# A change to a kernel

A Trainium2 kernel in raw Bass for eight cores. Each change is traced through the code before it is run; then its result is given, and at the end why.

## The inputs

From the reference program:

~~~python
kernel_name = 'mk_macaron_d1_jaxref_1024_d0da2c'
~~~

The reference program's inputs, by name, type and shape, before any split over the cores:

~~~text
L0_attn_hidden_states: float32 [8, 4096, 1024]
L0_attn_w_q: float32 [1024, 1024]
L0_attn_w_k: float32 [1024, 1024]
L0_attn_w_v: float32 [1024, 1024]
L0_attn_w_o: float32 [1024, 1024]
L0_attn_gate: float32 [1]
L0_attn_memory: float32 [1024, 1024]
L0_attn_memory_norm: float32 [1024]
L0_ffn_cn_w1: float32 [1024, 1024]
L0_ffn_cn_b1: float32 [1024]
L0_ffn_cn_w2: float32 [1024, 512]
L0_ffn_cn_b2: float32 [512]
L0_ffn_cn_w3: float32 [512, 256]
L0_ffn_cn_b3: float32 [256]
L0_ffn_cn_w4: float32 [256, 1]
L0_ffn_cn_b4: float32 [1]
L0_ffn_gc_w1: float32 [1024, 512]
L0_ffn_gc_b1: float32 [512]
L0_ffn_gc_w2: float32 [512, 256]
L0_ffn_gc_b2: float32 [256]
L0_ffn_gc_w3: float32 [256, 1]
L0_ffn_gc_b3: float32 [1]
L0_ffn_adaptive_range: float32 [1]
~~~

## The kernel

This version passes the check below. Parts that the changes do not touch are left out, as marked.

~~~python
import numpy as np
from contextlib import ExitStack
import concourse.bass as bass
import concourse.mybir as mybir
from concourse.bass_utils import run_bass_kernel_spmd
F32 = mybir.dt.float32
BF16 = mybir.dt.bfloat16
AF = mybir.ActivationFunctionType
ALU = mybir.AluOpType
AX = mybir.AxisListType
D = 1024
SEQ = 4096
DT = 8
T = 512
NB = SEQ // T
NTT = 4
LN_EPS = 1e-5
EPS = 1e-6
P_B1, P_B2, P_B3, P_GB1, P_GB2, P_MN, P_W4, P_GW3 = 0, 8, 12, 14, 18, 20, 28, 30
# ... lines 20 to 25 left out
FILL_FIRST = [(0, 0, 0), (2, 2, 5), (2, 3, 0)]
FOLD_ONLY = [(1, 1, 3), (1, 1, 3), (3, 3, 0)]
FOLD_MORE = [(3, 2, 0), (3, 2, 0), (3, 3, 0)]
VALUES = [(1, 1, 1), (1, 1, 1), (1, 1, 0)]
# ... lines 30 to 35 stand in the diff
P_SUMS = {4 * b + 7: b for b in range(2, NB - 1)}
P_LAST = 10
QK_ORDER = ["qk"] + ["kq"] * (NB - 1)
def qk_index(which, b, et):
# ... lines 40 to 42 left out
def part(table, k, place, first=0):
    first += sum(sum(f) for f in table[:k]) + sum(table[k][:place])
# ... lines 45 to 65 left out
    def up(self, key, by=1):
        self.n += by
        self.counts[key] = self.n
        return self.sem, by
    def at(self, key):
        if self.final:
            return self.sem, self.counts[key]
        return self.sem, self.counts.get(key, 1)
    def now(self):
        return self.sem, self.n
class Banks:
# ... lines 77 to 80 left out
    def take(self, key):
        self.slots[key] = (self.n % 8, self.n // 8)
        self.n += 1
        return self.slots[key]
    def at(self, key):
        if self.final:
            return self.slots[key]
        return self.slots.get(key, (0, 0))
# ... lines 89 to 92 left out
def emit(plan, final):
# ... lines 94 to 96 left out
    def din(name, shape):
        return nc.dram_tensor(name, shape, F32, kind="ExternalInput").ap()
# ... lines 99 to 115 left out
    x1_d = nc.dram_tensor("x1_d", [SEQ, D], F32, kind="Internal").ap()
    x2_d = nc.dram_tensor("x2_d", [SEQ, D], F32, kind="Internal").ap()
    top = [1152]
    def sb(name, shape, dt, off=None):
        n = int(np.prod(shape[1:])) * (4 if dt == F32 else 2)
        if off is None:
            off = top[0]
            top[0] += -(-n // 32) * 32
        return nc.alloc_sbuf_tensor_at(name, shape, dt, offset=off), off
    w1, _ = sb("w1", [128, DT, D], BF16)
    w2, _ = sb("w2", [128, DT, 512], BF16)
    w3, _ = sb("w3", [128, 4, 256], BF16)
    w4r, _ = sb("w4r", [128, 2, 128], BF16)
    gw3r, _ = sb("gw3r", [128, 2, 128], BF16)
    wq_sb, xa = sb("wq_sb", [128, DT, D], BF16)
    wk_sb, _ = sb("wk_sb", [128, DT, D], BF16)
    wvo, _ = sb("wvo", [128, DT, D], BF16)
    wmo, xa3 = sb("wmo", [128, DT, D], BF16)
    x0_ring, _ = sb("x0_ring", [128, 8, D], F32, xa + 16384)
    wv_st, _ = sb("wv_st", [128, DT, D], BF16, xa)
    wo_st, _ = sb("wo_st", [128, DT, D], BF16, xa + 16384)
    mem_st, _ = sb("mem_st", [128, DT, D], BF16, xa)
    gw1a, _ = sb("gw1a", [128, DT, 512], BF16, xa)
    gw2a, _ = sb("gw2a", [128, 4, 256], BF16, xa + 8192)
    u_x, _ = sb("u_x", [128, DT, T], BF16, xa3)
    v_x, _ = sb("v_x", [128, DT, T], BF16, xa3 + 8192)
    gw1c, _ = sb("gw1c", [128, DT, 512], BF16, xa + 16384)
    gw2c, _ = sb("gw2c", [128, 4, 256], BF16, xa + 16384 + 8192)
    s_f, sf = sb("s_f", [128, DT, D], F32)
    s_bf, sbf = sb("s_bf", [128, DT, D], BF16)
    u_a, _ = sb("u_a", [128, 2, DT, T], BF16, sf)
    v_a, _ = sb("v_a", [128, 2, DT, T], BF16, sf + 16384)
    u_c, _ = sb("u_c", [128, 2, DT, T], BF16, sf)
    v_c, _ = sb("v_c", [128, 2, DT, T], BF16, sf + 16384)
    p1_a, _ = sb("p1_a", [128, DT, T], BF16, sbf)
    h1_a, _ = sb("h1_a", [128, DT, T], BF16, sbf + 8192)
    p1_c, _ = sb("p1_c", [128, DT, T], BF16, sbf)
    h1_c, _ = sb("h1_c", [128, DT, T], BF16, sbf + 8192)
    xt, _ = sb("xt", [128, 2, DT, T], BF16)
    xr, xro = sb("xr", [128, 4, D], F32)
    xtok, _ = sb("xtok", [128, NTT, D], BF16)
    xtok_b, _ = sb("xtok_b", [128, NTT, D], BF16, xro)
    r0 = top[0]
    top[0] += 40960
    ffn = {}
    for ph in "AC":
        ffn[ph] = dict(
            w1n=sb("w1n_" + ph, [128, 4, D], BF16, r0 if ph == "A" else xa)[0],
            h2=sb("h2_" + ph, [128, 4, T], BF16, r0 + 16384)[0],
            h3=sb("h3_" + ph, [128, 2, T], BF16, r0 + 20480)[0],
            ctr=sb("ctr_" + ph, [128, 12, 32], F32, r0 + 22528)[0],
            kt=sb("kt_" + ph, [128, 2, T], F32, r0 + 32768 if ph == "A" else xa + 8192)[0],
            xs=sb("xs_" + ph, [128, 4, T], BF16, r0 + 36864 if ph == "A" else xa + 12288)[0],
            cbf=sb("cbf_" + ph, [128, T], BF16, r0 + 30720)[0],
            th=sb("th_" + ph, [128, 3, T], F32, r0 + 24576)[0])
    tq_a, _ = sb("tq_a", [128, 2, D], F32, r0 + 8192)
    tq_7, _ = sb("tq_7", [128, NTT, D], F32, sf)
# ... lines 173 to 178 stand in the diff
    sq, _ = sb("sq", [128, DT, T], BF16, r0 + 24576)
    a_t, _ = sb("a_t", [128, 1280], BF16, r0 + 32768)
    ebuf, _ = sb("ebuf", [128, 2, T], BF16, r0 + 36864)
    zmn, _ = sb("zmn", [128, DT, 2], BF16, r0 + 38912)
    A_OFF = [0, 512, 896, 1152]
    idb, _ = sb("idb", [128, 128], BF16)
    mask, _ = sb("mask", [128, T], BF16)
    onesz, _ = sb("onesz", [128, 128], BF16)
    pack, _ = sb("pack", [128, P_N], F32)
    ones32, _ = sb("ones32", [128, 128], F32, r0 + 24576)
    iota_a, _ = sb("iota_a", [128, 128], F32, r0 + 28672)
    iota_b, _ = sb("iota_b", [128, 128], F32, r0 + 29696)
    half, _ = sb("half", [128, 2], F32)
    misc, _ = sb("misc", [128, 16], F32)
    b4h, gb3h, kap, ar7 = (misc[:, i:i + 1] for i in range(4))
    tg, omg, gact, mnp = (misc[:, i:i + 1] for i in range(4, 8))
    c0 = {"A": misc[:, 8:9], "C": misc[:, 9:10]}
    gtan = {"A": misc[:, 10:11], "C": misc[:, 11:12]}
    gsig, actv = misc[:, 12:13], misc[:, 13:14]
    bnq, _ = sb("bnq", [128, 2, NTT, 4, 6], F32)
    mv, _ = sb("mv", [128, 2, NTT, 2], F32)
    st_r, _ = sb("st_r", [128, 32], F32)
    st_nm, _ = sb("st_nm", [128, 32], F32)
    st_nmr, _ = sb("st_nmr", [128, 32], F32)
    st_hr, _ = sb("st_hr", [128, 32], F32)
    st_ir, _ = sb("st_ir", [128, 32], F32, r0 + 24064)
    st_q, _ = sb("st_q", [128, 32], F32, r0 + 24192)
    st_mup, _ = sb("st_mup", [128, 32], F32, r0 + 24320)
    tmp, _ = sb("tmp", [128, 12, 4], F32)
    qsum, _ = sb("qsum", [128, NTT, 4], F32)
    ck, _ = sb("ck", [128, 3, NTT], F32, r0 + 24448)
    tk, _ = sb("tk", [128, 2, 8, NTT], F32)
    rlm, _ = sb("rlm", [128, 2, 2, NTT], F32, r0 + 35840)
    macc, _ = sb("macc", [128, DT, NB], F32)
    msum, _ = sb("msum", [128, DT], F32, r0 + 31744)
    m_bf, _ = sb("m_bf", [128, DT], BF16, r0 + 31776)
    h1g, _ = sb("h1g", [128, 4], BF16, r0 + 31808)
    h2g, _ = sb("h2g", [128, 2], BF16, r0 + 31840)
    zacc, _ = sb("zacc", [128, DT], F32, r0 + 35904)
    zf, _ = sb("zf", [128, DT], F32, r0 + 35936)
    assert top[0] <= 229344, top[0]
    ps = nc.alloc_psum_tensor("ps", [128, 8, 512], F32)
    def sem(name):
        return st.enter_context(nc.semaphore(name))
    def sig(name):
        return Signal(sem(name), plan.setdefault(name, {}), final)
    bank_full = [sem(f"bank_full{i}") for i in range(8)]
    bank_free = [sem(f"bank_free{i}") for i in range(8)]
    banks = Banks(plan.setdefault("banks", {}), final)
# ... lines 228 to 233 stand in the diff
    xn2_st = [sig(f"xn2_st{i}") for i in range(4)]
    xn3_st = [sig(f"xn3_st{i}") for i in range(4)]
    sk_st = sig("sk_st")
# ... lines 237 to 254 left out
    mul_ok = sig("mul_ok")
    pre_ok = sig("pre_ok")
    turn_ok = sig("turn_ok")
    h1_ok = sig("h1_ok")
    ctr_ok = sig("ctr_ok")
    tok_ok = sig("tok_ok")
    norm_ok = sig("norm_ok")
    x_ok = sig("x_ok")
    xs_ok = sig("xs_ok")
    tq_ok = sig("tq_ok")
    zinit_ok = sig("zinit_ok")
    msum_ok = sig("msum_ok")
    c0_ok = sig("c0_ok")
    e_ok = sig("e_ok")
# ... lines 269 to 274 stand in the diff
        return tq_7[:, tt, :] if b == NB - 1 else tq_a[:, tt % 2, :]
    def uv_buffers(ph, b):
        return ffn[ph]["u"][SLOT[ph][b]], ffn[ph]["v"][SLOT[ph][b]]
    def xtok_tile(ph, b, tt):
        return (xtok_b if ph == "P" and b % 2 == 1 else xtok)[:, tt, :]
    def xt_item(ph, b):
# ... lines 281 to 286 stand in the diff
        bk, use = banks.at(key)
        return bank_full[bk], use + 1
    def freed_at(key):
        bk, use = banks.at(key)
        return bank_free[bk], use + 1
    def tensor_program(te):
        def take(key):
            bk, use = banks.take(key)
            if use:
                te.wait_ge(bank_free[bk], use)
            return bk
        def transposes(ph, b):
            for bk2 in range(4):
# ... lines 300 to 309 left out
                i.then_inc(bank_full[bk], 1)
# ... lines 311 to 334 left out
        def layer2(ph, b, k):
            bks = [take(("L2", ph, b, k, et)) for et in range(4)]
# ... lines 337 to 347 left out
        def layer3(ph, b, k):
            bks = [take(("L3", ph, b, k, et)) for et in range(2)]
# ... lines 350 to 387 left out
        def fold_group(which, g):
            src = wv_st if which == "v" else mem_st
# ... lines 390 to 455 left out
        def memory_out(b, tt, eh):
# ... lines 457 to 466 left out
            i.then_inc(bank_full[bk], 1)
        def local_out(b, tt, eh):
# ... lines 469 to 482 left out
            i.then_inc(bank_full[bk], 1)
        def state_group(b, g):
# ... lines 485 to 492 left out
            i.then_inc(bank_full[bk], 1)
        def filler(ph, b, k, place):
            for kind, which, g in fillers(ph, b, k, place):
                if kind == "UV":
                    uv_group(ph, which, g)
                elif kind == "F":
# ... lines 499 to 501 left out
        def cycle(ph, b, k):
            layer2(ph, b, k)
            filler(ph, b, k, 0)
            layer3(ph, b, k)
# ... lines 506 to 511 stand in the diff
                  start=True, stop=True).then_inc(bank_full[bk], 1)
        transposes("P", 0)
        token_sums("P", 0)
# ... lines 515 to 563 left out
                    state_group(b, g)
        for g in range(NG):
            uv_group("C", 0, g)
            if g == 11:
# ... lines 568 to 576 stand in the diff
            if ph == "A" and b > 0:
                s.wait_ge(*xn2_st[tt].at(b - 1))
            elif ph == "A":
                s.wait_ge(*xn1_st[tt].at(4 * (NB - 2) + tt))
                s.wait_ge(*full_at(("M", "P", NB - 2)))
            elif ph == "B":
                s.wait_ge(*(xn3_st[tt].at(b - 1) if b > 0 else xn2_st[tt].at(NB - 1)))
                if b > 0 and tt == 0:
                    s.wait_ge(*full_at(("M", "B", b - 1)))
            elif b >= 2:
                s.wait_ge(*full_at(("M", "P", b - 2)))
                if b >= 4:
                    s.wait_ge(*xn1_st[i % 8].at(i - 8))
            if ph == "P":
                s.wait_ge(*x0_ld[i % 8].at(i))
                s.wait_ge(*stat_ok.at(i // 2))
                src, scale, bias = x0_ring[:, i % 8, :], st_r[:, i:i + 1], st_nmr[:, i:i + 1]
            elif ph == "A":
                s.wait_ge(*norm_ok.at(b))
                s.wait_ge(*x_ok.at((ph, i)))
                src, scale, bias = (xr[:, tt, :], tk[:, b % 2, 5, tt:tt + 1],
                                    tk[:, b % 2, 6, tt:tt + 1])
            else:
                s.wait_ge(*nrm_ok.at((b, tt)))
                src, scale, bias = xr[:, tt, :], st_r[:, i:i + 1], st_nmr[:, i:i + 1]
            s.activation(out=xtok_tile(ph, b, tt), in_=src, func=AF.Identity, scale=scale,
                         bias=bias).then_inc(*xn_ok.up((ph, b, tt)))
        def transposed(b):
            for bk2 in range(2):
                bk, use = banks.at(("T", "P", b, bk2))
                s.wait_ge(bank_full[bk], use + 1)
                s.activation(out=pair(xt[:, b], bk2),
                             in_=ps[:, bk, :].bitcast(BF16).rearrange("p (a t) -> p a t", a=2),
                             func=AF.Copy).then_inc(bank_free[bk], 1)
# ... lines 611 to 622 left out
        def spread(ph, b, tt):
            x, t, sc = xr[:, tt, :], spread_buffer(ph, b, tt), tk[:, b % 2]
            s.wait_ge(*tok_ok.at((ph, b)))
            s.wait_ge(*xr_ld[tt].at(xr_item(ph, 4 * b + tt)))
            if ph == "A" and b < NB - 1:
                if 4 * b + tt >= 2:
                    s.wait_ge(*x_ok.at((ph, 4 * b + tt - 2)))
            elif ph == "C" and b > 0:
                s.wait_ge(*x_ok.at((ph, 4 * b + tt - 4)))
            for q, src, m, a in ((0, 2, 1, 3), (1, 3, 2, 4), (2, 0, 2, 4), (3, 1, 1, 3)):
                i = s.activation(out=t[:, q * 256:(q + 1) * 256],
                                 in_=x[:, src * 256:(src + 1) * 256], func=AF.Identity,
                                 scale=sc[:, m, tt:tt + 1], bias=sc[:, a, tt:tt + 1])
            i.then_inc(*tq_ok.up((ph, b, tt)))
        def gelu1(ph, b, k, p):
            if k == 0:
                s.wait_ge(*freed_at(("UV", ph, b, 3 * (2 * p + 1) + 1)))
                src = pair(uv_buffers(ph, b)[0], p)
            else:
                s.wait_ge(*pre_ok.at((ph, b, k, p)))
                src = pair(ffn[ph]["p1"], p)
# ... lines 644 to 647 left out
        def gelu2(ph, b, k):
            for et in range(4):
                bk, use = banks.at(("L2", ph, b, k, et))
                s.wait_ge(bank_full[bk], use + 1)
                s.activation(out=ffn[ph]["h2"][:, et, :], in_=ps[:, bk, :], func=AF.Gelu,
                             bias=pack[:, P_B2 + et:P_B2 + et + 1]).then_inc(bank_free[bk], 1)
        def gelu3(ph, b, k):
            for et in range(2):
                bk, use = banks.at(("L3", ph, b, k, et))
                s.wait_ge(bank_full[bk], use + 1)
                s.activation(out=ffn[ph]["h3"][:, et, :], in_=ps[:, bk, :], func=AF.Gelu,
                             bias=pack[:, P_B3 + et:P_B3 + et + 1]).then_inc(bank_free[bk], 1)
        def tanh4(ph, b, k):
# ... lines 661 to 664 left out
            s.activation(out=ffn[ph]["th"][:, k, :], in_=ps[:, bk, :], func=AF.Tanh, scale=0.5,
                         bias=b4h).then_inc(bank_free[bk], 1)
        def gnet(ph, layer):
            bk, use = banks.at(("G", ph, layer))
            s.wait_ge(bank_full[bk], use + 1)
            if layer == 1:
                for et in range(4):
                    i = s.activation(out=h1g[:, et:et + 1], in_=ps[:, bk, et:et + 1], func=AF.Gelu,
                                     bias=pack[:, P_GB1 + et:P_GB1 + et + 1])
            elif layer == 2:
                for et in range(2):
                    i = s.activation(out=h2g[:, et:et + 1], in_=ps[:, bk, et:et + 1], func=AF.Gelu,
                                     bias=pack[:, P_GB2 + et:P_GB2 + et + 1])
            else:
                i = s.activation(out=gtan[ph], in_=ps[:, bk, 0:1], func=AF.Tanh, scale=0.5,
                                 bias=gb3h)
            i.then_inc(bank_free[bk], 1)
        def fold_group(which, g):
# ... lines 683 to 685 left out
            s.wait_ge(bank_full[bk], use + 1)
            dst = wvo if which == "v" else wmo
            s.activation(out=dst[:, g // 2, 0:T], in_=ps[:, bk, :],
                         func=AF.Copy).then_inc(bank_free[bk], 1)
        def value_group(b, g):
            bk, use = banks.at(("VO", b, g))
            s.wait_ge(bank_full[bk], use + 1)
            s.activation(out=v_sb[:, g // 2, (g % 2) * T:(g % 2 + 1) * T], in_=ps[:, bk, :],
                         func=AF.Copy).then_inc(bank_free[bk], 1)
# ... lines 695 to 702 left out
        def cycle(ph, b, k):
# ... lines 704 to 725 left out
            if b > 0 and k < 2:
                spread(ph, b - 1, 2 * k)
            if b > 0 and k == 2:
# ... lines 729 to 734 stand in the diff
            if n >= 2:
                s.wait_ge(*freed_at(qk_key(n - 2)))
            s.wait_ge(bank_full[bk], use + 1)
            s.activation(out=ebuf[:, n % 2, :], in_=ps[:, bk, :],
                         func=AF.Exp).then_inc(*e_ok.up(n))
        def state_group(b, g):
            dt, eh = g // 2, g % 2
            s.wait_ge(*freed_at(("S", b, g)))
            if b > 0 and g == 0:
                s.wait_ge(*full_at(("PL", b, NTT - 1, 1)))
# ... lines 745 to 747 left out
        s.wait_ge(*const_ld.at("pack"))
        s.activation(out=tg, in_=pack[:, P_GATE:P_GATE + 1], func=AF.Tanh,
                     scale=0.5).then_inc(*gate_ok.up("gate"))
        for tt in range(NTT):
# ... lines 752 to 769 left out
        for tt in range(1, NTT):
# ... lines 771 to 782 left out
        for b in range(NB):
# ... lines 784 to 801 left out
            for tt in range(3):
                normalize("B", b, tt)
        k_group("C", 0, 0)
        k_group("C", 0, 3)
        normalize("B", NB - 1, 3)
        nc.scalar.preload_act_table_set("gelu_and_others")
        for g in range(6, NG):
            k_group("C", 0, g)
            if g in (13, 16, 19):
# ... lines 811 to 821 stand in the diff
            v.wait_ge(*dve_seq.now())
        def statistics(ph, b, tt):
            if tt == 0 and b >= 2:
                v.wait_ge(*stat2_ok.at((ph, b - 2)))
            elif tt == 0 and ph == "B":
                v.wait_ge(*stat2_ok.at(("P", NB - 2 + b)))
            if ph == "P":
                v.wait_ge(*x0_ld[(4 * b + tt) % 8].at(4 * b + tt))
                src = x0_ring[:, (4 * b + tt) % 8, :]
            else:
                v.wait_ge(*freed_at(("PL", b, tt, 1)))
                src = xr[:, tt, :]
# ... lines 834 to 838 left out
        def transposed(b):
            for bk2 in range(2, 4):
                bk, use = banks.at(("T", "P", b, bk2))
                v.wait_ge(bank_full[bk], use + 1)
                v.tensor_copy(out=pair(xt[:, b], bk2),
                              in_=ps[:, bk, :].bitcast(BF16).rearrange("p (a t) -> p a t", a=2)
                              ).then_inc(bank_free[bk], 1)
        def uv_group(ph, b, g):
# ... lines 847 to 849 left out
            u, vv = uv_buffers(ph, b)
            bk, use = banks.at(("UV", ph, b, g))
            v.wait_ge(*freed_at(("UV", ph, b, 3 * et)))
            v.wait_ge(bank_full[bk], use + 1)
            if which == 1:
                v.scalar_tensor_tensor(out=u[:, et, :], in0=ps[:, bk, :],
                                       scalar=pack[:, P_B1 + et:P_B1 + et + 1],
                                       in1=ffn[ph]["kt"][:, et % 2, :], op0=ALU.add,
                                       op1=ALU.add).then_inc(bank_free[bk], 1)
            else:
                v.tensor_tensor(out=vv[:, et, :], in0=ffn[ph]["kt"][:, et % 2, :],
                                in1=ps[:, bk, :], op=ALU.subtract).then_inc(bank_free[bk], 1)
# ... lines 862 to 907 left out
        def token_couplings(ph, b):
            v.wait_ge(*freed_at(("L4", ph, b, 2)))
            if b > 0:
                v.wait_ge(*tok_ok.at((ph, b - 1)))
            rows = ffn[ph]["th"][:, :, :].rearrange("p k t -> p (k t)")
            for q in range(4):
                i = v.transpose(out=ffn[ph]["ctr"][32 * q:32 * q + 32, :, :],
                                in_=rows[32 * q:32 * q + 32, :].rearrange(
                                    "p (a t) -> p a t", t=128)[:, :, 32 * q:32 * q + 32])
            i.then_inc(*ctr_ok.up((ph, b)))
        def coupled(ph, b, k):
            u, vv = uv_buffers(ph, b)
            p1 = ffn[ph]["p1"]
            c = ffn[ph]["cbf"][:, :].unsqueeze(1).broadcast_to([128, 2, T])
            v.wait_ge(*freed_at(("L4", ph, b, k - 1)))
            step(v.tensor_scalar(out=ffn[ph]["cbf"][:, :], in0=ffn[ph]["th"][:, k - 1, :],
                                 scalar1=kap, scalar2=c0[ph], op0=ALU.mult, op1=ALU.add))
            term = p1 if k == 1 else u
            if k == 1:
                v.wait_ge(*freed_at(("UV", ph, b, NG - 1)))
            for p in range(5):
                if p < 4:
                    i = v.tensor_tensor(out=pair(term, p), in0=pair(vv, p), in1=c, op=ALU.mult)
                    i.then_inc(*mul_ok.up((ph, b, k, p)))
                if p > 0:
                    v.wait_ge(*mul_ok.at((ph, b, k, p - 1)))
                    i = v.tensor_tensor(out=pair(p1, p - 1), in0=pair(p1, p - 1),
                                        in1=pair(u, p - 1), op=ALU.add)
                    i.then_inc(*pre_ok.up((ph, b, k, p - 1)))
# ... lines 937 to 940 left out
        def turn(ph, b):
            u, vv = uv_buffers(ph, b)
            c = ffn[ph]["cbf"][:, :].unsqueeze(1).broadcast_to([128, 2, T])
            for p in range(5):
                if p < 4:
                    i = v.tensor_tensor(out=pair(u, p), in0=pair(u, p), in1=c, op=ALU.mult)
                    i.then_inc(*turn_ok.up((ph, b, p)))
                if p > 0:
                    v.wait_ge(*turn_ok.at((ph, b, p - 1)))
                    i = v.tensor_tensor(out=pair(vv, p - 1), in0=pair(vv, p - 1),
                                        in1=pair(u, p - 1), op=ALU.subtract)
# ... lines 952 to 958 stand in the diff
        def fold_group(which, g):
            if g % 2 == 0:
                return
            bk, use = banks.at(("F", which, g))
            v.wait_ge(bank_full[bk], use + 1)
            dst = wvo if which == "v" else wmo
            v.tensor_copy(out=dst[:, g // 2, T:D], in_=ps[:, bk, :]).then_inc(bank_free[bk], 1)
# ... lines 966 to 971 left out
        def cycle(ph, b, k):
# ... lines 973 to 976 left out
            if k > 0:
                coupled(ph, b, k)
                filler(ph, b, k - 1, 2)
                if b > 0:
                    combine(ph, b - 1, k - 1)
                if k == 1:
                    turn(ph, b)
                elif b > 0:
                    combine(ph, b - 1, 2)
            filler(ph, b, k, 0)
# ... lines 987 to 992 stand in the diff
            v.wait_ge(*e_ok.at(n))
            step(v.tensor_scalar(out=ebuf[:, n % 2, :], in0=ebuf[:, n % 2, :], scalar1=1.0,
                                 scalar2=None, op0=ALU.min))
            if which == "q":
                v.scalar_tensor_tensor(out=sq[:, et, :], in0=ps[:, bk, :], scalar=1.0,
                                       in1=ebuf[:, n % 2, :], op0=ALU.add,
                                       op1=ALU.max).then_inc(bank_free[bk], 1)
            else:
                if et == 0:
                    v.wait_ge(*(sk_st.at(b - 1) if b else norm_ok.at(NB - 1)))
                v.scalar_tensor_tensor(out=sk[:, et, :], in0=ps[:, bk, :], scalar=1.0,
                                       in1=ebuf[:, n % 2, :], op0=ALU.add, op1=ALU.max,
                                       accum_out=zacc[:, et:et + 1]).then_inc(bank_free[bk], 1)
        def state(b):
            for g in range(16):
# ... lines 1008 to 1010 left out
                v.wait_ge(bank_full[bk], use + 1)
# ... lines 1012 to 1016 left out
                i.then_inc(bank_free[bk], 1)
        def attention(b):
            if b == 0:
                step(v.memset(zmn[:, :, :], 0.0))
                v.tensor_copy(out=zmn[:, :, 1],
                              in_=pack[:, P_MN:P_MN + DT]).then_inc(*zmn_ok.up(0))
# ... lines 1023 to 1098 left out
        bk, use = banks.at(("ACTIVE",))
        v.wait_ge(bank_full[bk], use + 1)
        v.tensor_scalar(out=actv, in0=ps[:, bk, 0:1], scalar1=EPS, scalar2=None,
                        op0=ALU.is_ge).then_inc(bank_free[bk], 1)
        v.wait_ge(bank_free[bk], use + 1)
        v.tensor_tensor(out=gact, in0=gsig, in1=actv, op=ALU.mult).then_inc(*misc_ok.up("misc"))
        v.wait_ge(*misc_ok.at("misc"))
        for tt in range(NTT):
# ... lines 1107 to 1135 left out
        token_couplings("A", NB - 1)
        combine("A", NB - 2, 3)
        for b in range(NB):
            attention(b)
        for g in range(NG):
            uv_group("C", 0, g)
            if g == 11:
                token_sums("B", NB - 1)
# ... lines 1144 to 1156 stand in the diff
            g.wait_ge(*pool_seq.now())
        def tt_(o, a, b, op):
            step(g.tensor_tensor(out=o, in0=a, in1=b, op=op))
        def ts_(o, a, s1, s2, op0, op1=None):
            if op1 is None:
                step(g.tensor_scalar(out=o, in0=a, scalar1=s1, scalar2=None, op0=op0))
            else:
                step(g.tensor_scalar(out=o, in0=a, scalar1=s1, scalar2=s2, op0=op0, op1=op1))
# ... lines 1165 to 1192 left out
        def tile_statistics(b, tt):
            n = 4 * b + tt
            mean, var = mv[:, b % 2, tt, 0:1], mv[:, b % 2, tt, 1:2]
            g.wait_ge(*bn_ok.at(("B", b, tt)))
# ... lines 1197 to 1205 left out
        def couplings(ph, b):
# ... lines 1207 to 1209 left out
            g.wait_ge(*ctr_ok.at((ph, b)))
            g.wait_ge(*c0_ok.at(ph))
            if b > 1:
                g.wait_ge(*x_ok.at((ph, 4 * (b - 2) + 3)))
# ... lines 1214 to 1217 left out
            c1, c2, c3 = (ck[:, i, :] for i in range(3))
# ... lines 1219 to 1232 left out
            g.tensor_tensor(out=o[4], in0=t[7], in1=t[8],
                            op=ALU.subtract).then_inc(*tok_ok.up((ph, b)))
            if ph == "A":
                g.wait_ge(*tok_ok.at((ph, b)))
# ... lines 1237 to 1240 left out
                tt_(t[4], t[1], t[1], ALU.mult)
                tt_(t[2], t[2], t[4], ALU.add)
                tt_(t[2], t[2], st_q[:, c], ALU.mult)
                tt_(t[4], t[1], st_mup[:, c], ALU.mult)
                tt_(t[6], t[4], t[4], ALU.mult)
                tt_(t[2], t[2], t[6], ALU.subtract)
                ts_(t[2], t[2], LN_EPS, None, ALU.add)
                tt_(o[5], t[2], half[:, 0:1].broadcast_to([128, 4]), ALU.pow)
# ... lines 1249 to 1254 stand in the diff
            g.wait_ge(*(freed_at(("PL", b, tt, 1)) if ph == "B" else x_ok.at((ph, i))))
            g.dma_start(out=dst[i * 128:(i + 1) * 128, :],
                        in_=xr[:, tt, :]).then_inc(*xr_st[tt].up(xr_item(ph, i), 16))
# ... lines 1258 to 1262 left out
        def load(dst, src, n, step, signal, key):
            for t in range(0, n, step):
                g.dma_start(out=dst[:, t:t + step, :],
                            in_=src[:, t:t + step, :]).then_inc(*signal.up(key, 16))
# ... lines 1267 to 1310 left out
        for tt in range(NTT):
            store_tile("A", NB - 1, tt)
        for tt in range(NTT):
            store_normalized("A", NB - 1, tt)
        for b in range(NB):
# ... lines 1316 to 1319 left out
            for tt in range(NTT):
                tile_statistics(b, tt)
                store_tile("B", b, tt)
# ... lines 1323 to 1334 stand in the diff
        def load_tiles(ph, b):
            src = {"A": hs, "B": x1_d, "C": x2_d}[ph]
            for tt in range(NTT):
                i = 4 * b + tt
                n = xr_item(ph, i)
                if n < 4:
                    q.wait_ge(*full_at(("M", "P", NB - 1)))
                    for k in range(4, 8):
                        q.wait_ge(*xn1_st[k].at(4 * (NB - 2) + k))
                if n >= 4:
                    q.wait_ge(*xr_st[tt].at(n - 4))
                    before = "ABC"[(n - 4) // 32], ((n - 4) % 32) // 4
                    if before[0] != "C":
# ... lines 1348 to 1353 stand in the diff
            if n < NB:
                q.wait_ge(*freed_at(("UV", "A", n, NG - 1)))
            elif n < 2 * NB:
# ... lines 1357 to 1359 left out
            for tt in range(NTT):
                if ph == "A":
                    q.wait_ge(*xn1_st[(4 * b + tt) % 8].at(4 * b + tt))
                else:
                    q.wait_ge(*(xn2_st if ph == "B" else xn3_st)[tt].at(b))
            q.dma_start(out=xt[:, b % 2], in_=src[b],
                        transpose=True).then_inc(*xt_ld[b % 2].up((ph, b), 16))
        def transpose_sk(b):
# ... lines 1368 to 1371 left out
            if b > 0:
                q.wait_ge(*full_at(("S", b - 1, 15)))
            else:
                q.wait_ge(*x_ok.at(("A", 4 * NB - 5)))
            q.dma_start(out=skt[:, :, :], in_=sk_d[b],
                        transpose=True).then_inc(*skt_ld.up(b, 16))
        q.dma_start(out=pack[:, :], in_=packed).then_inc(*const_ld.up("pack", 16))
# ... lines 1379 to 1403 left out
        for b in range(NB):
            if b == 0:
                transpose_sk(b)
            load_tiles("B", b)
            if 0 < b < NB - 1:
                transpose_sk(b)
            if b + 2 < NB:
                load_xt("B", b + 2)
            else:
                load_xt("C", b + 2 - NB)
        load_tiles("C", 0)
        load_xt("C", 2)
# ... lines 1416 to 1422 stand in the diff
        blk.vector(vector_program)
        blk.gpsimd(gpsimd_program)
        blk.sync(sync_program)
# ... lines 1426 to 1467 left out
~~~

## The check

Each version is built for the chip and then run in the instruction-level simulator with its race detector on. The run must end, and the outputs must be finite and agree with the reference within bounds. A version can fail by a data race, a semaphore race, a deadlock, NaN or inf, wrong values, a read of memory that it has not written, or a refusal by the build. The simulator fills memory that was never written with NaN and refuses most reads of bytes that still belong to an earlier tile.

## Change 1, to the kernel above

~~~diff
--- before.py
+++ after.py
@@ -30,6 +30,8 @@
 AHEAD = {"A": [2, 3, 4, None, 5, 6, 7, None], "C": [1, 2, 3, 4, 5, 6, 7, None]}
 SLOT = {"A": [0, 1, 2, 0, 1, 0, 1, 0], "C": [0, 1, 0, 1, 0, 1, 0, 1]}
 FOLD_V, FOLD_M = 3, 5
+LAST = NB - 1
+HT = T // 2
 P_UV = {**{4 + i: (0, i) for i in range(8)}, **{12 + i: (1, i) for i in range(5)},
         18: (1, 5), 19: (1, 6), 20: (1, 7), 24: (2, 0), 25: (2, 1)}
 P_L2, P_L3, P_L4 = 17, 19, 20
@@ -173,6 +175,9 @@
     tq_c, _ = sb("tq_c", [128, NTT, D], F32, xa + 32768)
     ffn["A"].update(u=[u_a[:, 0], u_a[:, 1], u_x], v=[v_a[:, 0], v_a[:, 1], v_x], p1=p1_a, h1=h1_a)
     ffn["C"].update(u=[u_c[:, 0], u_c[:, 1]], v=[v_c[:, 0], v_c[:, 1]], p1=p1_c, h1=h1_c)
+    xr_7, _ = sb("xr_7", [128, NTT, D], F32, xa3)
+    tq_7c, _ = sb("tq_7c", [128, NTT, D], F32, r0)
+    lin, _ = sb("lin", [128, 2, 5, NTT], F32, r0 + 24064)
     v_sb, _ = sb("v_sb", [128, NTT, D], BF16, r0)
     skt, _ = sb("skt", [128, NTT, D], BF16, r0 + 8192)
     sk, _ = sb("sk", [128, DT, T], BF16, r0 + 16384)
@@ -228,6 +233,7 @@
     const_ld = sig("const_ld")
     x0_ld = [sig(f"x0_ld{i}") for i in range(8)]
     xr_ld = [sig(f"xr_ld{i}") for i in range(4)]
+    xr_7_ld = [sig(f"xr_7_ld{i}") for i in range(4)]
     xr_st = [sig(f"xr_st{i}") for i in range(4)]
     xt_ld = [sig(f"xt_ld{i}") for i in range(2)]
     xn1_st = [sig(f"xn1_st{i}") for i in range(8)]
@@ -269,6 +275,11 @@
     rlm_ok = sig("rlm_ok")
     zmn_ok = sig("zmn_ok")
     sbf_ok = sig("sbf_ok")
+    lin_ok = sig("lin_ok")
+    tkl_ok = sig("tkl_ok")
+    tql_ok = sig("tql_ok")
+    tqa_ok = sig("tqa_ok")
+    tqp_ok = sig("tqp_ok")
     def spread_buffer(ph, b, tt):
         if ph == "C":
             return tq_c[:, tt, :]
@@ -281,6 +292,8 @@
         return "ABC".index(ph) * NB + b
     def xr_item(ph, tile):
         return "ABC".index(ph) * 32 + tile
+    def half_of(x, h):
+        return x[..., h * HT:(h + 1) * HT]
     def pair(x, p):
         return x[:, 2 * p:2 * p + 2, :]
     def full_at(key):
@@ -506,6 +519,52 @@
             filler(ph, b, k, 1)
             layer4(ph, b, k)
             filler(ph, b, k, 2)
+        def last_layer2(k, h, bks, kts):
+            for kt in kts:
+                if kt % 2 == 0:
+                    te.wait_ge(*h1_ok.at(("C", LAST, 0, kt // 2) if k == 0 else
+                                         ("C", LAST, k, kt // 2, h)))
+                for et in range(4):
+                    if kt == 0:
+                        bks.append(take(("L2", "C", LAST, k, et, h)))
+                    i = te.matmul(out=ps[:, bks[et], 0:HT], lhsT=w2[:, kt, et * 128:(et + 1) * 128],
+                                  rhs=half_of(ffn["C"]["h1"][:, kt, :], h), start=(kt == 0),
+                                  stop=(kt == DT - 1))
+                    if kt == DT - 1:
+                        i.then_inc(bank_full[bks[et]], 1)
+        def last_layer3(k, h):
+            bks = [take(("L3", "C", LAST, k, et, h)) for et in range(2)]
+            for kt in range(4):
+                te.wait_ge(*freed_at(("L2", "C", LAST, k, kt, h)))
+                for et in range(2):
+                    i = te.matmul(out=ps[:, bks[et], 0:HT], lhsT=w3[:, kt, et * 128:(et + 1) * 128],
+                                  rhs=half_of(ffn["C"]["h2"][:, kt, :], h), start=(kt == 0),
+                                  stop=(kt == 3))
+                    if kt == 3:
+                        i.then_inc(bank_full[bks[et]], 1)
+        def last_layer4(k, h):
+            bk = take(("L4", "C", LAST, k, h))
+            for kt in range(2):
+                te.wait_ge(*freed_at(("L3", "C", LAST, k, kt, h)))
+                i = te.matmul(out=ps[:, bk, 0:HT], lhsT=w4r[:, kt, :],
+                              rhs=half_of(ffn["C"]["h3"][:, kt, :], h),
+                              start=(kt == 0), stop=(kt == 1))
+            i.then_inc(bank_full[bk], 1)
+        def last_cycles():
+            behind = None
+            for k in range(3):
+                for h in range(2):
+                    bks = []
+                    last_layer2(k, h, bks, range(0, 3))
+                    if behind is not None:
+                        last_layer3(*behind)
+                    last_layer2(k, h, bks, range(3, 6))
+                    if behind is not None:
+                        last_layer4(*behind)
+                    last_layer2(k, h, bks, range(6, 8))
+                    behind = k, h
+            last_layer3(*behind)
+            last_layer4(*behind)
         bk = take(("ACTIVE",))
         te.wait_ge(*misc_ok.at("mn"))
         te.matmul(out=ps[:, bk, 0:1], lhsT=ones32[:, :], rhs=mnp,
@@ -568,9 +627,10 @@
                 token_sums("B", NB - 1)
             if g in (13, 16, 19):
                 gnet("C", (13, 16, 19).index(g) + 1)
-        for b in range(NB):
+        for b in range(LAST):
             for k in range(3):
                 cycle("C", b, k)
+        last_cycles()
     def scalar_program(s):
         def normalize(ph, b, tt):
             i = 4 * b + tt
@@ -729,6 +789,60 @@
                 spread(ph, b - 1, 3)
                 if ph == "A":
                     normalize("A", b - 1, 2)
+        def last_gelu1(k, h, p):
+            s.wait_ge(*pre_ok.at(("C", LAST, k, p, h)))
+            s.activation(out=half_of(pair(ffn["C"]["h1"], p), h),
+                         in_=half_of(pair(ffn["C"]["p1"], p), h),
+                         func=AF.Gelu).then_inc(*h1_ok.up(("C", LAST, k, p, h)))
+        def last_gelu2(k, h, et):
+            bk, use = banks.at(("L2", "C", LAST, k, et, h))
+            s.wait_ge(bank_full[bk], use + 1)
+            s.activation(out=half_of(ffn["C"]["h2"][:, et, :], h), in_=ps[:, bk, 0:HT], func=AF.Gelu,
+                         bias=pack[:, P_B2 + et:P_B2 + et + 1]).then_inc(bank_free[bk], 1)
+        def last_gelu3(k, h):
+            for et in range(2):
+                bk, use = banks.at(("L3", "C", LAST, k, et, h))
+                s.wait_ge(bank_full[bk], use + 1)
+                s.activation(out=half_of(ffn["C"]["h3"][:, et, :], h), in_=ps[:, bk, 0:HT],
+                             func=AF.Gelu,
+                             bias=pack[:, P_B3 + et:P_B3 + et + 1]).then_inc(bank_free[bk], 1)
+        def last_tanh(k, h):
+            if k == 0 and h == 0:
+                s.wait_ge(*ctr_ok.at(("C", LAST - 1)))
+            bk, use = banks.at(("L4", "C", LAST, k, h))
+            s.wait_ge(bank_full[bk], use + 1)
+            s.activation(out=half_of(ffn["C"]["th"][:, k, :], h), in_=ps[:, bk, 0:HT], func=AF.Tanh,
+                         scale=0.5, bias=b4h).then_inc(bank_free[bk], 1)
+        def last_cycles():
+            for k in range(3):
+                for h in range(2):
+                    nxt = (k, 1) if h == 0 else (k + 1, 0)
+                    first = nxt[0] == 0 or nxt[0] == 3
+                    last_gelu2(k, h, 0)
+                    last_gelu2(k, h, 1)
+                    if not first:
+                        last_gelu1(*nxt, 0)
+                    last_gelu2(k, h, 2)
+                    if not first:
+                        last_gelu1(*nxt, 1)
+                    last_gelu2(k, h, 3)
+                    if not first:
+                        last_gelu1(*nxt, 2)
+                        last_gelu1(*nxt, 3)
+                    last_gelu3(k, h)
+                    last_tanh(k, h)
+                    if (k, h) == (0, 1):
+                        spread("C", LAST - 1, 0)
+                    elif (k, h) == (1, 1):
+                        spread("C", LAST - 1, 1)
+            s.wait_ge(*tkl_ok.at(1))
+            s.wait_ge(*xr_7_ld[2].at("ld"))
+            sc = tk[:, LAST % 2]
+            for q, src, m, a in ((0, 2, 1, 3), (1, 3, 2, 4), (2, 0, 2, 4), (3, 1, 1, 3)):
+                i = s.activation(out=tq_7c[:, 2, q * 256:(q + 1) * 256],
+                                 in_=xr_7[:, 2, src * 256:(src + 1) * 256], func=AF.Identity,
+                                 scale=sc[:, m, 2:3], bias=sc[:, a, 2:3])
+            i.then_inc(*tqa_ok.up(2))
         def elu(b, which, et):
             n = qk_index(which, b, et)
             bk, use = banks.at(("QK", which, b, et))
@@ -811,11 +925,10 @@
                 gnet("C", (13, 16, 19).index(g) + 1)
         for p in range(4):
             gelu1("C", 0, 0, p)
-        for b in range(NB):
+        for b in range(LAST):
             for k in range(3):
                 cycle("C", b, k)
-        for tt in range(NTT):
-            spread("C", NB - 1, tt)
+        last_cycles()
     def vector_program(v):
         def step(i):
             i.then_inc(*dve_seq.up(dve_seq.n))
@@ -952,7 +1065,10 @@
             step(i)
         def combine(ph, b, tt):
             x = xr[:, tt, :]
-            v.wait_ge(*tq_ok.at((ph, b, tt)))
+            if (ph, b) == ("C", LAST - 1) and tt > 1:
+                v.wait_ge(*tqp_ok.at(tt))
+            else:
+                v.wait_ge(*tq_ok.at((ph, b, tt)))
             v.scalar_tensor_tensor(out=x, in0=x, scalar=tk[:, b % 2, 0, tt:tt + 1],
                                    in1=spread_buffer(ph, b, tt), op0=ALU.mult,
                                    op1=ALU.add).then_inc(*x_ok.up((ph, 4 * b + tt)))
@@ -987,6 +1103,102 @@
             filler(ph, b, k, 1)
             if k == 2 and b + 1 < NB and AHEAD[ph][b + 1] is not None:
                 feature_sums(ph, AHEAD[ph][b + 1])
+        def last_coupled(k, h):
+            u, vv = uv_buffers("C", LAST)
+            p1 = ffn["C"]["p1"]
+            c = half_of(ffn["C"]["cbf"], h)
+            cb = c.unsqueeze(1).broadcast_to([128, 2, HT])
+            v.wait_ge(*freed_at(("L4", "C", LAST, k - 1, h)))
+            step(v.tensor_scalar(out=c, in0=half_of(ffn["C"]["th"][:, k - 1, :], h),
+                                 scalar1=kap, scalar2=c0["C"], op0=ALU.mult, op1=ALU.add))
+            term = p1 if k == 1 else u
+            for p in range(5):
+                if p < 4:
+                    i = v.tensor_tensor(out=half_of(pair(term, p), h), in0=half_of(pair(vv, p), h),
+                                        in1=cb, op=ALU.mult)
+                    i.then_inc(*mul_ok.up(("C", LAST, k, p, h)))
+                if p > 0:
+                    v.wait_ge(*mul_ok.at(("C", LAST, k, p - 1, h)))
+                    i = v.tensor_tensor(out=half_of(pair(p1, p - 1), h),
+                                        in0=half_of(pair(p1, p - 1), h),
+                                        in1=half_of(pair(u, p - 1), h), op=ALU.add)
+                    i.then_inc(*pre_ok.up(("C", LAST, k, p - 1, h)))
+        def last_turn(h):
+            u, vv = uv_buffers("C", LAST)
+            c = half_of(ffn["C"]["cbf"], h).unsqueeze(1).broadcast_to([128, 2, HT])
+            for p in range(5):
+                if p < 4:
+                    i = v.tensor_tensor(out=half_of(pair(u, p), h), in0=half_of(pair(u, p), h), in1=c,
+                                        op=ALU.mult)
+                    i.then_inc(*turn_ok.up(("C", LAST, p, h)))
+                if p > 0:
+                    v.wait_ge(*turn_ok.at(("C", LAST, p - 1, h)))
+                    i = v.tensor_tensor(out=half_of(pair(vv, p - 1), h),
+                                        in0=half_of(pair(vv, p - 1), h),
+                                        in1=half_of(pair(u, p - 1), h), op=ALU.subtract)
+            step(i)
+        def last_columns(k, h):
+            v.wait_ge(*freed_at(("L4", "C", LAST, k, h)))
+            if k == 0 and h == 0:
+                v.wait_ge(*tok_ok.at(("C", LAST - 1)))
+            row = half_of(ffn["C"]["th"][:, k, :], h)
+            n = 4 * k + 2 * h
+            for q in range(4):
+                i = v.transpose(out=ffn["C"]["ctr"][32 * q:32 * q + 32, n:n + 2, :],
+                                in_=row[32 * q:32 * q + 32, :].rearrange(
+                                    "p (a t) -> p a t", t=128)[:, :, 32 * q:32 * q + 32])
+            i.then_inc(*ctr_ok.up(("C", LAST, k, h)))
+        def last_scalars(h):
+            n = 8 + 2 * h
+            o = tk[:, LAST % 2, 0:5, 2 * h:2 * h + 2]
+            th = ffn["C"]["ctr"][:, n:n + 2, 0].unsqueeze(1).broadcast_to([128, 5, 2])
+            v.wait_ge(*ctr_ok.at(("C", LAST, 2, h)))
+            v.wait_ge(*lin_ok.at(h))
+            v.wait_ge(*x_ok.at(("C", 4 * LAST - 5)))
+            step(v.tensor_tensor(out=o, in0=lin[:, 1, :, 2 * h:2 * h + 2], in1=th, op=ALU.mult))
+            v.tensor_tensor(out=o, in0=o, in1=lin[:, 0, :, 2 * h:2 * h + 2],
+                            op=ALU.add).then_inc(*tkl_ok.up(h))
+        def last_spread(tt):
+            v.wait_ge(*tkl_ok.at(tt // 2))
+            v.wait_ge(*xr_7_ld[tt].at("ld"))
+            sc = tk[:, LAST % 2]
+            for q, src, m, a in ((0, 2, 1, 3), (1, 3, 2, 4), (2, 0, 2, 4), (3, 1, 1, 3)):
+                i = v.tensor_scalar(out=tq_7c[:, tt, q * 256:(q + 1) * 256],
+                                    in0=xr_7[:, tt, src * 256:(src + 1) * 256],
+                                    scalar1=sc[:, m, tt:tt + 1], scalar2=sc[:, a, tt:tt + 1],
+                                    op0=ALU.mult, op1=ALU.add)
+            i.then_inc(*tql_ok.up(tt))
+        def last_combine(tt):
+            x = xr_7[:, tt, :]
+            v.wait_ge(*(tqa_ok if tt == 2 else tql_ok).at(tt))
+            v.scalar_tensor_tensor(out=x, in0=x, scalar=tk[:, LAST % 2, 0, tt:tt + 1],
+                                   in1=tq_7c[:, tt, :], op0=ALU.mult,
+                                   op1=ALU.add).then_inc(*x_ok.up(("C", 4 * LAST + tt)))
+        def last_cycles():
+            token_couplings("C", LAST - 1)
+            combine("C", LAST - 2, 3)
+            for h in range(2):
+                last_coupled(1, h)
+                last_turn(h)
+                last_columns(0, h)
+            last_coupled(2, 0)
+            last_columns(1, 0)
+            combine("C", LAST - 1, 0)
+            last_coupled(2, 1)
+            last_columns(1, 1)
+            combine("C", LAST - 1, 2)
+            combine("C", LAST - 1, 3)
+            last_columns(2, 0)
+            last_scalars(0)
+            combine("C", LAST - 1, 1)
+            for tt in range(2):
+                last_spread(tt)
+                last_combine(tt)
+            last_columns(2, 1)
+            last_scalars(1)
+            last_spread(3)
+            last_combine(3)
+            last_combine(2)
         def elu(b, which, et):
             n = qk_index(which, b, et)
             bk, use = banks.at(("QK", which, b, et))
@@ -1144,13 +1356,10 @@
                 mean_of_tokens("C")
         feature_sums("C", 1)
         coupling_offset("C")
-        for b in range(NB):
+        for b in range(LAST):
             for k in range(3):
                 cycle("C", b, k)
-        token_couplings("C", NB - 1)
-        combine("C", NB - 2, 3)
-        for tt in range(NTT):
-            combine("C", NB - 1, tt)
+        last_cycles()
     def gpsimd_program(g):
         def step(i):
             i.then_inc(*pool_seq.up(pool_seq.n))
@@ -1249,6 +1458,53 @@
                 tt_(t[4], st_nm[:, c], t[4], ALU.subtract)
                 g.tensor_tensor(out=o[6], in0=t[4], in1=o[5],
                                 op=ALU.mult).then_inc(*norm_ok.up(b))
+        def pool_spread(b, tt):
+            x, t, sc = xr[:, tt, :], spread_buffer("C", b, tt), tk[:, b % 2]
+            g.wait_ge(*tok_ok.at(("C", b)))
+            g.wait_ge(*xr_ld[tt].at(xr_item("C", 4 * b + tt)))
+            g.wait_ge(*x_ok.at(("C", 4 * b + tt - 4)))
+            for q, src, m, a in ((0, 2, 1, 3), (1, 3, 2, 4), (2, 0, 2, 4), (3, 1, 1, 3)):
+                i = g.tensor_scalar(out=t[:, q * 256:(q + 1) * 256],
+                                    in0=x[:, src * 256:(src + 1) * 256],
+                                    scalar1=sc[:, m, tt:tt + 1], scalar2=sc[:, a, tt:tt + 1],
+                                    op0=ALU.mult, op1=ALU.add)
+            i.then_inc(*tqp_ok.up(tt))
+        def last_couplings(h):
+            c, hr, nm = slice(2 * h, 2 * h + 2), st_hr, st_nm
+            n = slice(4 * LAST + 2 * h, 4 * LAST + 2 * h + 2)
+            base, slope = [lin[:, 0, i, c] for i in range(5)], [lin[:, 1, i, c] for i in range(5)]
+            t = [tmp[:, i, 0:2] for i in range(8)]
+            g.wait_ge(*ctr_ok.at(("C", LAST, 1, h)))
+            for k in range(2):
+                ts_(ck[:, k, c], ffn["C"]["ctr"][:, 4 * k + 2 * h:4 * k + 2 * h + 2, 0], kap, c0["C"],
+                    ALU.mult, ALU.add)
+            c1, c2 = ck[:, 0, c], ck[:, 1, c]
+            tt_(t[0], c1, c2, ALU.mult)
+            ts_(t[0], t[0], -1.0, 1.0, ALU.mult, ALU.add)
+            tt_(t[1], c1, c2, ALU.add)
+            tt_(slope[1], t[0], hr[:, n], ALU.mult)
+            tt_(base[1], t[1], hr[:, n], ALU.mult)
+            ts_(base[0], slope[1], 1.0, None, ALU.add)
+            ts_(slope[0], base[1], -1.0, None, ALU.mult)
+            ts_(base[2], base[1], -1.0, None, ALU.mult)
+            ts_(slope[2], slope[1], -1.0, None, ALU.mult)
+            tt_(t[2], slope[1], base[1], ALU.add)
+            tt_(t[3], slope[1], base[1], ALU.subtract)
+            tt_(base[3], t[2], nm[:, n], ALU.mult)
+            tt_(base[4], t[3], nm[:, n], ALU.mult)
+            tt_(slope[3], t[3], nm[:, n], ALU.mult)
+            ts_(slope[4], base[3], -1.0, None, ALU.mult)
+            for i in range(5):
+                ts_(t[4], slope[i], c0["C"], None, ALU.mult)
+                tt_(base[i], base[i], t[4], ALU.add)
+            i = g.tensor_scalar(out=lin[:, 1, :, c], in0=lin[:, 1, :, c], scalar1=kap, scalar2=None,
+                                op0=ALU.mult)
+            i.then_inc(*lin_ok.up(h))
+        def store_last(tt):
+            i = 4 * LAST + tt
+            g.wait_ge(*x_ok.at(("C", i)))
+            g.dma_start(out=out[i * 128:(i + 1) * 128, :],
+                        in_=xr_7[:, tt, :]).then_inc(*xr_st[tt].up(xr_item("C", i), 16))
         def store_tile(ph, b, tt):
             dst = {"A": x1_d, "B": x2_d, "C": out}[ph]
             i = 4 * b + tt
@@ -1323,12 +1579,22 @@
                 if tt > 0:
                     store_normalized("B", b, tt - 1)
             store_normalized("B", b, NTT - 1)
-        for b in range(NB):
+        for b in range(LAST):
             couplings("C", b)
             if b > 0:
                 store_tile("C", b - 1, 3)
-            for tt in range(3 if b < NB - 1 else NTT):
-                store_tile("C", b, tt)
+            if b < LAST - 1:
+                for tt in range(3):
+                    store_tile("C", b, tt)
+        pool_spread(LAST - 1, 2)
+        pool_spread(LAST - 1, 3)
+        last_couplings(0)
+        store_tile("C", LAST - 1, 0)
+        last_couplings(1)
+        for tt in (2, 3, 1):
+            store_tile("C", LAST - 1, tt)
+        for tt in (0, 1, 3, 2):
+            store_last(tt)
         for tt in range(NTT):
             g.wait_ge(*xr_st[tt].at(xr_item("C", 4 * (NB - 1) + tt)))
     def sync_program(q):
@@ -1348,6 +1614,13 @@
                         q.wait_ge(*xn_ok.at((before[0], before[1], tt)))
                 q.dma_start(out=xr[:, tt, :],
                             in_=src[i * 128:(i + 1) * 128, :]).then_inc(*xr_ld[tt].up(n, 16))
+        def load_last():
+            q.wait_ge(*full_at(("PL", LAST, NTT - 1, 1)))
+            for tt in range(NTT):
+                i = 4 * LAST + tt
+                q.wait_ge(*xr_st[tt].at(xr_item("B", i)))
+                q.dma_start(out=xr_7[:, tt, :],
+                            in_=x2_d[i * 128:(i + 1) * 128, :]).then_inc(*xr_7_ld[tt].up("ld", 16))
         def load_xt(ph, b):
             src = {"A": xn1_d, "B": xn2_d, "C": xn3_d}[ph]
             n = xt_item(ph, b) - 2
@@ -1416,7 +1689,9 @@
         for b in range(1, NB):
             if b + 2 < NB:
                 load_xt("C", b + 2)
-            load_tiles("C", b)
+            if b < LAST:
+                load_tiles("C", b)
+        load_last()
     with nc.Block() as blk:
         blk.tensor(tensor_program)
         blk.scalar(scalar_program)
~~~

### Trace

**Step 1. Hunks in order.**
- Constants: `LAST` = 7, `HT` = 256.
- Buffers: `xr_7` at `xa3`, `tq_7c` at `r0` (16384 B each), `lin` at `r0+24064`.
- Signals: `xr_7_ld[4]`, `lin_ok`, `tkl_ok`, `tql_ok`, `tqa_ok`, `tqp_ok`. Helper: `half_of`.
- Tensor: `last_layer2/3/4` and `last_cycles`, one bank per half-width output; the loop stops at `LAST`.
- Scalar: half-width gelus and tanh, spreads of block 6 tiles 0 and 1, final spread of tile 2.
- Vector: `combine` picks `tqp_ok`; half-width coupling, turn, columns, scalars, spread, combine.
- Pool: `pool_spread`, `last_couplings`, `store_last`, new store order.
- Sync: `load_last` replaces `load_tiles("C", 7)`.

**Step 2. Space.** `wmo` is 8·1024·2 = 16384 B at `xa3`, and `xr_7` is 4·1024·4 = 16384 B. `tq_c` covers `xa+32768` to `xa+49152`, the `wvo` region, so it ends where `xr_7` starts. `tq_7c` covers `r0` to `r0+16384`; phase C keeps `w1n` at `xa`, and `h2_C` starts at `r0+16384`. `lin` is 2·5·4·4 = 160 B, from 24064 to 24224. `ctr` ends at 22528+1536 = 24064, `ck` starts at 24448 and `th` at 24576. `lin` does cover `st_ir` and the start of `st_q`, but `sk` (16384 to 24576) already overwrote them in phase B, and the printed `st_q` use sits under `ph == "A"`. `top` does not move.

**Step 3. Who last used `wmo`?** Could `xr_7` arrive while it is read? `load_last` waits `full_at(("PL", LAST, NTT - 1, 1))`, the last output group of phase B. The bodies of `memory_out` and `local_out` are left out. Matmuls complete in program order, so earlier readers are covered; it is not printed that none comes later. `x2_d` rows are guarded by `xr_st[tt].at(xr_item("B", i))`.

**Step 4. Banks.** Takes run L2(0,0)×4, L2(0,1)×4, L3(0,0)×2, L4(0,0), L2(1,0)×4. The ninth take needs L2(0,0) et0 freed, which `last_gelu2(0,0,0)` does. L4(0,0) takes et2's bank. L2(1,0) then needs et3 of (0,0) and et0 to et2 of (0,1), whose full signals precede it on the tensor queue. Each open group has its own bank, so `start` in one cannot clear another's bits.

**Step 5. Deadlock, first trips.** L2(0,0) and L2(0,1) need only `("C", 7, 0, p)`, raised by full-width `gelu1` in block 6's cycle (lines left out; b+1 = 7 exists). Scalar finishes `gelu2`, `gelu3`, `tanh` of (0,0) while L3 and L4 of (0,0) sit inside L2(0,1). `last_coupled(1,0)` then runs. Scalar trip (0,1) calls `last_gelu1(1,0,p)`, which feeds L2(1,0). Tensor meets L3(0,1) after kt 0..2, needing p 0 and 1 and all four `gelu2(0,1)`. L4(0,1) follows kt 3..5, needing p 2, and scalar issues p 2 and 3 before `gelu3(0,1)`. No cycle forms.

**Step 6. Middle and last trips.** Scalar (1,0) needs `pre_ok` (1,·,1), from `last_coupled(1,1)`, gated by tanh(0,1), already issued. Scalar (1,1) needs `last_coupled(2,0)`, gated by tanh(1,0). Scalar (2,0) needs `last_coupled(2,1)`, which stands after `combine("C", 6, 0)`; that waits for the spread issued after tanh(0,1). At (2,1), `nxt` is (3,0) and is skipped.

**Step 7. Is h1 overwritten early?** `last_gelu1(1,0)` writes half 0, read by L2(0,0), whose full signals scalar has waited for. `last_gelu1(1,1)` writes half 1, read by L2(0,1), waited for in the previous trip. For `h2`, `gelu3(0,0)` waited for L3(0,0) before `gelu2(1,0)`; tanh gives the same for `h3`.

**Step 8. The dropped wait `freed_at(UV, NG-1)`.** `coupled` had it at k = 1; `last_coupled` does not. Is the last write to `vv` complete? The Trainium skill's VectorE page says a same-engine read after write is unsafe unordered, so the question is real. UV(7,23) took a bank no later than block 6's last filler. The next eight takes end within L2(0,1), so that bank's `te.wait_ge(bank_free[bk], use)` happens before L3(0,0). L4(0,0), its tanh and the wait in `last_coupled(1,0)` follow. The order exists by transitivity, without the removed line.

**Step 9. u, vv, p1, cbf.** `last_turn` writes u after `gelu1(7,0)` read it, through L4. Its final `step(i)` orders `vv` before `last_coupled(2,h)`. The k = 2 add writes p1 half h after `last_gelu1(1,h)` read it, through `freed_at(L4,1,h)`. `cbf` half is stepped before use.

**Step 10. ctr and th.** The first `last_tanh` waits `ctr_ok(C,6)`, so `token_couplings` has read `th`. The first `last_columns` waits `tok_ok(C,6)`, so Pool has read `ctr`. Slots n = 4k+2h give 0..11, matching the old layout; the shape [32, 2, 32] agrees on both sides.

**Step 11. Algebra.** Coupling and turn multiply by (1−ic1)(1−ic2). With A = 1−c1c2 and B = c1+c2, the third factor gives real A−B·c3 and imaginary magnitude B+A·c3. `base[1]`=B·hr, `slope[1]`=A·hr; `base[0]`=1+A·hr, `slope[0]`=−B·hr. Row 3 has base (A+B)·hr·nm and slope (A−B)·hr·nm; row 4 has (A−B) and −(A+B). Then c3 = kap·th+c0 is folded: base += slope·c0, slope ·= kap. `slope[4]` copies `base[3]` before the fold. All consistent with the quadrant table used by `spread`; the old formulas are left out.

**Step 12. tk and lin.** `last_scalars` writes `tk[:,1,0:5]`, last read for block 5; it waits `x_ok` 23, after all block 5 combines. Shapes are [128,5,2] throughout. Pool writes `lin` half 1 while Vector may read half 0: interleaved but disjoint bytes.

**Step 13. Pool order.** `couplings("C",6)` and `store_tile(5,3)` precede `pool_spread`, so sync can load xr tile 3 of block 6. `pool_spread` waits `x_ok` 22 and 23 before reusing `tq_c`. `last_couplings(0)` needs columns(1,0), and `last_couplings(1)` needs columns(1,1); both stand before Vector's wait on `lin_ok`. `store_tile(6,1)` needs a combine that follows only `lin_ok(0)`. Pool operands are all SBUF.

**Step 14. Two stores on one semaphore.** Stores 24+tt and 28+tt may both be in flight on `xr_st[tt]`. The DMA page warns about intermediate values. The only later wait is the final one, for the full total, which both must complete. Each `xr_7_ld[tt]` has one DMA.

**Step 15. Tail.** Tile 2 is spread by Scalar after `tkl_ok(1)` and combined after `tqa_ok(2)`. Combines run 0, 1, 3, 2, and so does `store_last`, matching `x_ok` counts. Every key waited on has an `up`. `half_of` indexes with an ellipsis on handles; the Trainium skill does not say whether that is accepted.

**Step 16. Weighing.** No printed line leads to a fault. The riskiest access is `last_coupled(1,0)` reading `vv` without the UV wait, closed by `te.wait_ge(bank_free[bk], use)` in `take`. Next is `xr_7` over `wmo`, closed by the PL wait as far as the lines show. The forecast is a pass, with residual doubt on hidden lines.

Verdict before the run: it passes the check (chance of passing: 82 in 100).

### Result

The version passed the check. It also gave the right result on a Trainium2 chip.

## Why change 1 passed

A near version failed with a semaphore race:

~~~text
SemaphoreRace: SP (I-19692) increments semaphore 127:xr_ld2 from 368 to 384 and is not ordered after Pool (I-19003)'s wait for it >= 368, which can be met by SP (I-19684) (incremented it to 368) and also by this update: on hardware the wait may pass after either.
~~~

From that version to this one (the hunks that bear on the fault; 3 others are left out):

~~~diff
--- before.py
+++ after.py
@@ -234,4 +234,5 @@
     x0_ld = [sig(f"x0_ld{i}") for i in range(8)]
     xr_ld = [sig(f"xr_ld{i}") for i in range(4)]
+    xr_7_ld = [sig(f"xr_7_ld{i}") for i in range(4)]
     xr_st = [sig(f"xr_st{i}") for i in range(4)]
     xt_ld = [sig(f"xt_ld{i}") for i in range(2)]
@@ -835,5 +837,5 @@
                         spread("C", LAST - 1, 1)
             s.wait_ge(*tkl_ok.at(1))
-            s.wait_ge(*xr_ld[2].at(xr_item("C", 4 * LAST + 2)))
+            s.wait_ge(*xr_7_ld[2].at("ld"))
             sc = tk[:, LAST % 2]
             for q, src, m, a in ((0, 2, 1, 3), (1, 3, 2, 4), (2, 0, 2, 4), (3, 1, 1, 3)):
@@ -1159,5 +1161,5 @@
         def last_spread(tt):
             v.wait_ge(*tkl_ok.at(tt // 2))
-            v.wait_ge(*xr_ld[tt].at(xr_item("C", 4 * LAST + tt)))
+            v.wait_ge(*xr_7_ld[tt].at("ld"))
             sc = tk[:, LAST % 2]
             for q, src, m, a in ((0, 2, 1, 3), (1, 3, 2, 4), (2, 0, 2, 4), (3, 1, 1, 3)):
@@ -1606,13 +1608,18 @@
                     for k in range(4, 8):
                         q.wait_ge(*xn1_st[k].at(4 * (NB - 2) + k))
-                if (ph, b) == ("C", LAST):
-                    q.wait_ge(*full_at(("PL", NB - 1, NTT - 1, 1)))
-                elif n >= 4:
+                if n >= 4:
                     q.wait_ge(*xr_st[tt].at(n - 4))
                     before = "ABC"[(n - 4) // 32], ((n - 4) % 32) // 4
                     if before[0] != "C":
                         q.wait_ge(*xn_ok.at((before[0], before[1], tt)))
-                q.dma_start(out=(xr_7 if (ph, b) == ("C", LAST) else xr)[:, tt, :],
+                q.dma_start(out=xr[:, tt, :],
                             in_=src[i * 128:(i + 1) * 128, :]).then_inc(*xr_ld[tt].up(n, 16))
+        def load_last():
+            q.wait_ge(*full_at(("PL", LAST, NTT - 1, 1)))
+            for tt in range(NTT):
+                i = 4 * LAST + tt
+                q.wait_ge(*xr_st[tt].at(xr_item("B", i)))
+                q.dma_start(out=xr_7[:, tt, :],
+                            in_=x2_d[i * 128:(i + 1) * 128, :]).then_inc(*xr_7_ld[tt].up("ld", 16))
         def load_xt(ph, b):
             src = {"A": xn1_d, "B": xn2_d, "C": xn3_d}[ph]
@@ -1683,5 +1690,7 @@
             if b + 2 < NB:
                 load_xt("C", b + 2)
-            load_tiles("C", b)
+            if b < LAST:
+                load_tiles("C", b)
+        load_last()
     with nc.Block() as blk:
         blk.tensor(tensor_program)
~~~

The easiest place to break is a count whose next increment is ordered neither after the waits for the last one nor after the increments those waits counted. Tile 2 gets 8 loads per phase, so on `xr_ld[2]` block 6 of "C" is load 23 (23·16 = 368) and block 7 is load 24 (384). In the near version the block 7 load took only the `full_at(("PL", NB - 1, NTT - 1, 1))` wait, which phase B meets, and skipped `q.wait_ge(*xr_st[tt].at(n - 4))`. The Pool wait for 368, likely `g.wait_ge(*xr_ld[tt].at(xr_item("C", 4 * b + tt)))` in `pool_spread(LAST - 1, 2)`, could thus meet either increment: the printed race.

Here `load_last` raises `xr_7_ld[tt]`, once per tile, and its readers wait `xr_7_ld[tt].at("ld")`; `xr_ld[2]` ends at 368. The kernel before the change kept one semaphore safely: its block 7 load waited for the store of block 6, which follows the combine and the spread that consumed load 23.

The rule is the message's; the DMA page gives the chip side, two DMAs in flight sharing one semaphore. In this kernel Vector alone raises `tql_ok` (tiles 0, 1, 3) and Scalar alone raises `tqa_ok` (tile 2); the printed hunks do not show how the near version raised them, and its message names no race there. The new kernel also gave the right result on a chip.

The trace in hindsight. The forecast was right. Step 14 decided it: "Each `xr_7_ld[tt]` has one DMA", beside the check that the stores sharing `xr_st[tt]` meet only the final full wait. It did not say what sharing `xr_ld` would have cost, nor check that `tqa_ok` and `tql_ok` have one raising engine each. Recounted: 368 and 384 are loads 23 and 24; `lin` is 160 B; the `x_ok` items 22 and 23 hold. Steps 3, 5, 8 and 11 rested partly on left-out lines. The result settles step 3's doubt about a later reader of `wmo` as far as the detector sees, and step 15's about the ellipsis in `half_of`.

To carry over. When a load is moved to its own buffer and started earlier, check whether the wait dropped with the old buffer also kept its semaphore's increment behind every wait for the previous count; if so, and nothing else orders that increment after those waits or after the increments they counted, the early load needs its own semaphore.
